# A change to a kernel

A Trainium2 kernel in raw Bass. Each change is traced through the code before it is run; then its result is given, and at the end why.

## The inputs

The reference program's inputs, by name, type and shape:

~~~text
x: float32 [4, 512, 256]
ctx_1024: float32 [4, 1024, 256]
L0_attn_Wq: float32 [256, 256]
L0_attn_bq: float32 [256]
L0_attn_Wk: float32 [256, 256]
L0_attn_bk: float32 [256]
L0_attn_Wv: float32 [256, 2048]
L0_attn_bv: float32 [2048]
L0_attn_gamma: float32 [256]
L0_attn_beta: float32 [256]
L0_xattn_Wq: float32 [256, 1024]
L0_xattn_Wk: float32 [256, 1024]
L0_xattn_Wv: float32 [256, 1024]
L0_xattn_Wo: float32 [1024, 256]
L0_ffn_router_w: float32 [8, 256]
L0_ffn_w1_w: float32 [8, 1024, 256]
L0_ffn_w1_b: float32 [8, 1024]
L0_ffn_w2_w: float32 [8, 256, 1024]
L0_ffn_w2_b: float32 [8, 256]
L0_ffn_wg_w: float32 [8, 1024, 256]
L0_ffn_wg_b: float32 [8, 1024]
L1_attn_W_qkv: float32 [256, 768]
L1_attn_qn_w: float32 [256]
L1_attn_kn_w: float32 [256]
L1_attn_W_out: float32 [256, 256]
L1_attn_b_out: float32 [256]
L1_xattn_Wv: float32 [16, 16]
L1_xattn_Wk: float32 [16, 16]
L1_xattn_Wq: float32 [16, 16]
L1_xattn_Wo: float32 [256, 256]
L1_xattn_bo: float32 [256]
L1_ffn_gate_w: float32 [16, 256]
L1_ffn_w_gate: float32 [16, 256, 128]
L1_ffn_w_up: float32 [16, 256, 128]
L1_ffn_w_down: float32 [16, 128, 256]
L1_ffn_sw_gate: float32 [256, 128]
L1_ffn_sw_up: float32 [256, 128]
L1_ffn_sw_down: float32 [128, 256]
~~~

## The kernel

This version passes the check below. Parts that the changes do not touch are left out, as marked.

~~~python
from contextlib import ExitStack
import numpy as np
import concourse.bass as bass
from concourse import mybir
F32 = mybir.dt.float32
F32R = mybir.dt.float32r
BF16 = mybir.dt.bfloat16
I32 = mybir.dt.int32
ALU = mybir.AluOpType
ACT = mybir.ActivationFunctionType
AX = mybir.AxisListType
P = 128
NT = 16
NB = 4
D = 256
S = 512
SX = 1024
# ... lines 18 to 20 left out
NBLK = (2 * NT * P + 8 * (BLK - 1)) // BLK
# ... lines 22 to 25 left out
    def wait_ge(self, sem, n):
        if n > self.met.get(sem.name, 0):
            self.met[sem.name] = n
            self.e.wait_ge(sem, n)
class Turns:
    def __init__(self, banks):
        self.banks, self.order, self.at = banks, [], {}
# ... lines 33 to 35 left out
    def bank(self, *use):
        return self.banks[self.at[use] % len(self.banks)]
# ... lines 38 to 40 left out
def program(nc, a, out):
    with ExitStack() as ctx:
        def sem(name):
            return ctx.enter_context(nc.semaphore(name))
# ... lines 45 to 47 left out
        def stage_sems(c, k, tag, names, skip=0):
            first = kept + k % 2 * set_n + skip
            assert skip + len(names.split()) <= set_n
            return {n: c.enter_context(nc.semaphore(f"{tag}_{n}", first + i)) for i, n in enumerate(names.split())}
# ... lines 52 to 59 left out
        def sbuf(c, name, shape, dt=F32):
            return c.enter_context(nc.sbuf_tensor(name, shape, dt))
# ... lines 62 to 65 left out
        PS = ctx.enter_context(nc.psum_tensor("PS", [P, 8, 512], F32))
        one_bank = [PS[:, i, :] for i in range(8)]
        x = sbuf(ctx, "x", [P, NT, D])
        xT = sbuf(ctx, "xT", [P, 2, NT * P])
# ... lines 70 to 91 left out
        def dve_norm(dve, j, b, dst=None):
# ... lines 93 to 98 left out
        def pe_turn(pe, j, b, h, bank, src=None):
# ... lines 100 to 107 left out
        def act_turn(act, j, b, h, bank, cols=None):
# ... lines 109 to 112 left out
            for k in range(2):
                if cols is None:
                    act.e.activation(o[:, k], v[:, k], ACT.Copy).then_inc(ln["xt"], 1)
                else:
                    act.e.activation(o[:, k], v[:, k], ACT.Identity, bias=cols[:, 1, k:k + 1],
                                     scale=cols[:, 0, k:k + 1]).then_inc(ln["xt"], 1)
        def attention(c, stage, tag, n, nh, nk, dvp, chunks, scale, group, n_out, zero, at, own):
# ... lines 120 to 122 left out
            T = nh * kt_n
# ... lines 124 to 126 left out
            KS = [sbuf(c, f"{tag}KS{i}", [P, len(chunks), nh, nk], F32R) for i in range(NBUF)]
            QS = [sbuf(c, f"{tag}QS{i}", [P, len(chunks), nh, S], F32R) for i in range(NBUF)]
            V = [sbuf(c, f"{tag}V{i}", [P, kt_n, nh // 2, 6 if wide_v else 5, dvp], F32R) for i in range(NBUF)]
# ... lines 130 to 134 left out
            Mx = [sbuf(c, f"{tag}Mx{i}", [P, nh, 4, halves]) for i in range(2)]
            Mq = [sbuf(c, f"{tag}Mq{i}", [P, 4, nh]) for i in range(2)]
            NMt = sbuf(c, f"{tag}NM", [32 + nh, S], F32R)
            NM = [NMt[0:nh, :], NMt[32:32 + nh, :]]
            stk, row = ([s[f"{w}{i}"] for i in range(k)] for w, k in (("stk", 3), ("row", 2)))
            n_stk, n_max = own["n_stk"], nh * 4 * halves
            ring = Turns(one_bank[0:3])
# ... lines 142 to 169 left out
            def pe_prog(pe):
                own["begin"]("pe", pe)
                for u, t in windows():
                    gt = u * T + t
                    if 0 <= u < n:
# ... lines 175 to 180 left out
                        for ci, (r0, r1) in enumerate(chunks):
                            rows = r1 if ci < last else 97
# ... lines 183 to 185 left out
                    for lag, src, low in ((LH, Ph, False), (LL, Pl, True)):
# ... lines 187 to 191 left out
                        ob = one_bank[6 + gh % 2]
# ... lines 193 to 213 left out
                    for name, v, i in side(u, t):
                        if name == "max":
                            h, qt, half = i // (4 * halves), i // halves % 4, i % halves
# ... lines 217 to 231 left out
            def act_prog(act):
                own["begin"]("act", act)
                for u, t in windows():
                    gt = u * T + t
                    if 0 <= u < n:
# ... lines 237 to 240 left out
                        bias = own["bias"](act, u, kt)
# ... lines 242 to 249 left out
                    if 0 <= gv < n * T and gv % kt_n == kt_n - 1:
                        v, h = gv // T, gv % T // kt_n
                        gh = v * nh + h
                        ob, rows = one_bank[6 + gh % 2], slice(dvp * h, dvp * h + dvp)
# ... lines 254 to 262 left out
            def dve_prog(dve):
                own["begin"]("dve", dve)
                dve.wait_ge(g["ident"], 16)
                for u, t in windows():
                    gt = u * T + t
# ... lines 268 to 274 left out
                    if not wide_v and 0 <= gv < n * T and gv % kt_n == kt_n - 1:
                        v, h = gv // T, gv % T // kt_n
                        gh, low, rows = v * nh + h, (0, 64)[h % 2], slice(32 * h, 32 * h + 32)
# ... lines 278 to 280 left out
                    for name, v, i in side(u, t):
                        if name == "max":
                            h, qt, half = i // (4 * halves), i // halves % 4, i % halves
# ... lines 284 to 287 left out
                                dve.e.tensor_reduce(o, bank, AX.X, ALU.max).then_inc(s["red"], 1)
# ... lines 289 to 302 left out
                            dve.e.tensor_scalar(NM[v % 2], ring.bank("turn", v, 0)[0:nh, :], -1.0, None,
                                                ALU.mult).then_inc(s["nm"], 1)
# ... lines 305 to 311 left out
                            dve.e.tensor_tensor(o, o, rr, ALU.mult).then_inc(s["rec"], 1)
                        else:
                            own["dve"](dve, k, name, v, i)
            def pool_prog(pool):
# ... lines 316 to 326 left out
                for u, t in windows():
                    gt = u * T + t
# ... lines 329 to 349 left out
        def l0_attention(c, w_x, cT_x):
# ... lines 351 to 356 left out
            wv = sbuf(c, "a_wv", [P, 2, 8 * D])
            bvb = sbuf(c, "a_bvb", [P, 8 * D])
            zt = sbuf(c, "zt", [P, NBLK * BLK * D // P // 16])
            ck = [sbuf(c, f"a_ck{i}", [P, S], F32R) for i in range(2)]
            cq = [sbuf(c, f"a_cq{i}", [P, S], F32R) for i in range(2)]
# ... lines 362 to 395 left out
            def pe(pe, k, name, u, i):
# ... lines 397 to 415 left out
                elif name == "ot" and hg:
                    half, g2 = i % 2, i // 2
# ... lines 418 to 426 left out
            def act(act, k, name, u, i):
                s, b, hg = k["s"], u // 2, u % 2
                if name in ("k", "q"):
                    dst, col, j = (ck, 3, 2 * u) if name == "k" else (cq, 2, 2 * u + 1)
# ... lines 431 to 433 left out
                    act.e.activation(dst[0][:], k["ring"].bank(name, u, i), ACT.Identity,
                                     bias=cols[:, col, hg:hg + 1]).then_inc(s["hi"], 1)
# ... lines 436 to 446 left out
            def dve(dve, k, name, u, i):
                s, b, hg = k["s"], u // 2, u % 2
                if name in ("klo", "qlo"):
                    dst, col, j = (ck, 3, 2 * u) if name == "klo" else (cq, 2, 2 * u + 1)
# ... lines 451 to 453 left out
                    dve.e.scalar_tensor_tensor(dst[1][:], k["ring"].bank(name[0], u, 0), cols[:, col, hg:hg + 1],
                                               dst[0][:].bitcast(F32), ALU.add, ALU.subtract).then_inc(s["lo"], 1)
# ... lines 456 to 458 left out
                    dve.e.tensor_tensor(vf[:], k["ring"].bank("v", u, 0).rearrange("p (t n) -> p t n", t=4),
                                        bvs[:, hg * P:(hg + 1) * P].unsqueeze(1).broadcast_to([P, 4, P]),
                                        ALU.add).then_inc(w["vb"], 1)
# ... lines 462 to 466 left out
                        dve.e.tensor_tensor(k["V"][u % 3][:, :, gg, 0:5:4, :], v[:, gg],
                                            k["V"][u % 3][:, :, gg, 1:4:2, :].bitcast(F32), ALU.subtract).then_inc(s["vlo"], 1)
                elif name == "ot" and hg:
                    half, g2 = i % 2, i // 2
# ... lines 471 to 476 left out
                        dve.e.tensor_tensor(xv, vw[:, :, gi, :], xv, ALU.add).then_inc(s["res"], 1)
# ... lines 478 to 505 left out
            def sp(sp, k, name, u, i):
                if name in ("klo", "qlo"):
                    s, src = k["s"], ck if name == "klo" else cq
                    dst, order = (k["KS"], (0, 0, 1)) if name == "klo" else (k["QS"], (0, 1, 0))
# ... lines 510 to 519 left out
            def put(t, *items):
                at.setdefault(t, []).extend(items)
# ... lines 522 to 540 left out
            once = {}
# ... lines 542 to 546 left out
            return attention(c, 0, "a", 8, 4, S, 32, [(0, 96)], 32 ** -0.5, 2, 2, False, at, dict(
                n_stk=24, n_vhi=2, n_zf=0, uses=uses, released=released, begin=begin, once=once, mask=None,
                bias=lambda act, u, kt: 0.0, pe=pe, act=act, dve=dve, pool=pool, sp=sp))
        def l0_cross(c, cT, w):
            wo = sbuf(c, "x_wo", [P, 8, D])
            ck = [sbuf(c, f"x_ck{i}", [P, SX], F32R) for i in range(2)]
            cq = [sbuf(c, f"x_cq{i}", [P, S], F32R) for i in range(2)]
            ind = sbuf(c, "x_ind", [P, 512], BF16)
            counts = sbuf(c, "x_sums", [P, 2, 8])
            ones = sbuf(c, "x_ones", [P, P], BF16)
# ... lines 557 to 643 left out
            def dve(dve, k, name, u, i):
# ... lines 645 to 649 left out
                elif name == "cnt" and hp == 0:
# ... lines 651 to 654 left out
                    dve.e.tensor_scalar(mb[b % 2][:, i * 512:(i + 1) * 512], k["ring"].bank("mb", u, i), 0.5, NEG,
                                        ALU.is_lt, ALU.mult).then_inc(xw["mb"], 1)
                    dve.e.tensor_copy(counts[:, :, i * 4:i * 4 + 4],
                                      k["ring"].bank("kb", u, i)[:, 0:8].rearrange("p (k q) -> p k q", k=2)).then_inc(xw["cnt"], 1)
                    if i == 1:
                        kv = kb[b % 2]
                        dve.wait_ge(xw["cnt"], 2 * b + 2)
                        dve.wait_ge(s["exp"], (u - 8) * k["T"])
                        dve.e.tensor_tensor(kv[:], counts[:, 0, :], counts[:, 1, :], ALU.add).then_inc(xw["kb"], 1)
                        dve.wait_ge(xw["kb"], 2 * b + 1)
                        dve.e.tensor_scalar(kv[:], kv[:], 0.5, NEG, ALU.is_lt, ALU.mult).then_inc(xw["kb"], 1)
                elif name in ("klo", "qlo"):
                    j = 3 * u + (i if name == "klo" else 2)
                    dve.wait_ge(s["hi"], j + 1)
                    if u > 0:
                        dve.wait_ge(k["stk"][(u - 1) % 3], 16 * 12 * ((u - 1) // 3 + 1))
                    r = slice(i * 512, i * 512 + 512)
                    hi, lo = (ck[0][:, r], ck[1][:, r]) if name == "klo" else (cq[0][:], cq[1][:])
                    dve.e.tensor_tensor(lo, k["ring"].bank(name[0], u, i), hi.bitcast(F32), ALU.subtract).then_inc(s["lo"], 1)
                elif name == "vlo":
                    dve.wait_ge(s["vhi"], 2 * u + i + 1)
                    dve.wait_ge(s["vl"], (u - 2) * k["T"])
                    v = k["ring"].bank("v", u, i).rearrange("p (q s c) -> p q s c", q=4, s=2)
                    vt = k["V"][u % 3][:, i * 4:i * 4 + 4, 0, :, :]
                    dve.e.tensor_tensor(vt[:, :, 3:6:2, :], v, vt[:, :, 0:3:2, :].bitcast(F32), ALU.subtract).then_inc(s["vlo"], 1)
                elif name == "wo" and hp % 2:
                    xv = x[:, 4 * b + i, :]
                    dve.wait_ge(s["ob"], 4 * (u // 2) + i + 1)
                    dve.e.tensor_tensor(xv, k["ring"].bank("wo", u, i)[:, 0:D], xv, ALU.add).then_inc(s["res"], 1)
                elif name == "st" and hp == 7:
                    dve.wait_ge(s["res"], 16 * (b + 1))
# ... lines 686 to 688 left out
            def mask(dve, s, u, i, half, bank, o):
                b = u // 8
                dve.wait_ge(xw["mb"], 2 * b + 2)
                dve.wait_ge(s["red"], 16 * u + i - 1)
                return dve.e.tensor_tensor_reduce(junk[i % 2][:], bank, mb[b % 2][:, half * 512:half * 512 + 512],
                                                  1.0, -3e38, ALU.add, ALU.max, o)
            def bias(act, u, kt):
# ... lines 696 to 700 left out
            def sp(sp, k, name, u, i):
                s = k["s"]
                if (name, i) in (("klo", 1), ("qlo", 0)):
                    key = name == "klo"
                    src, dst, order = (ck, k["KS"], (0, 0, 1)) if key else (cq, k["QS"], (0, 1, 0))
                    sp.wait_ge(s["lo"], 3 * u + (2 if key else 3))
                    sp.wait_ge(s["score"], (u - 2) * k["T"])
                    for h in range(2):
                        for (d, ch), j in zip(((0, 0), (64, 0), (0, 1)), order):
                            sp.e.dma_start(dst[u % 3][d:d + 64, ch, h, :].bitcast(F32),
                                           src[j][64 * h:64 * h + 64, :].bitcast(F32)).then_inc(k["stk"][u % 3], 16)
                elif (name, i) == ("vlo", 1):
                    sp.wait_ge(s["vm"], 2 * u + 2)
                    if u + 1 < k["n"]:
                        sp.e.dma_start(w[:], a["x_w"][(u + 1) % 8]).then_inc(xw["w"], 16)
                    if u % 8 == 7 and u // 8 + 1 < NB:
                        sp.e.dma_start(cT[:], a["ctxT"][u // 8 + 1]).then_inc(xw["c"], 16)
            at = {}
            def put(t, *items):
                at.setdefault(t, []).extend(items)
# ... lines 721 to 733 left out
            put(8, ("qlo", 2, 0))
# ... lines 735 to 738 left out
            for j in range(4):
                put(5 + j, ("rec", -1, j))
                put(7 + j, ("wo", -1, j))
            put(15, ("st", -1, 0))
            put(2, ("nr", -2, 0))
            put(14, ("tp", -2, 0))
            put(15, ("tp", -2, 1))
            return attention(c, 1, "x", 32, 2, SX, 64, [(0, 128), (0, 64)], 0.125, 2, 1, True, at, dict(
# ... lines 747 to 763 stand in the diff
            OT = [sbuf(c, f"y_OT{i}", [P, 4, S]) for i in range(2)]
            Mx = [sbuf(c, f"y_Mx{i}", [P, 4, 4, 2]) for i in range(2)]
            Mq = [sbuf(c, f"y_Mq{i}", [P, 4, 4]) for i in range(2)]
            NMt = sbuf(c, "y_NM", [36, S], F32R)
            NM = [NMt[0:4, :], NMt[32:36, :]]
            ring = Turns(one_bank[5:8])
            ob = one_bank[4]
            at = {t: [] for t in range(T)}
            for j in range(32):
                at[(j // 4 - 3) % T].append(("max", 2 if j < 12 else 1, j))
# ... lines 774 to 799 stand in the diff
            def side(u, t):
# ... lines 801 to 807 stand in the diff
                        o.append((name, v, i))
                return o
            for u, t in windows():
                for name, v, i in side(u, t):
                    if name in ("max", "turn", "k", "q", "v", "wo"):
                        ring.add(name, v, i)
                    elif name == "tp":
                        ring.add("tp", 20 + v // 4, i)
            def take(pe, *use):
                prev = ring.before(*use)
                if prev is not None:
                    name, v, i = prev
                    if name == "max":
                        pe.wait_ge(s["red"], 32 * v + i + 1)
# ... lines 822 to 828 stand in the diff
                        pe.wait_ge(s["res"], 4 * (v // 4) + i + 1)
                    elif name == "tp":
# ... lines 831 to 839 stand in the diff
            def values(pe, gv):
                if not 0 <= gv < n * T:
                    return
                v, kt = gv // T, gv % T
                if kt == 0:
                    pe.wait_ge(s["ev"], v)
                    pe.wait_ge(s["vc"], 2 * (v // 2) + 2)
                    pe.wait_ge(s["one"], 2)
                for h in range(4):
                    pe.wait_ge(s["exp"], 2 * gv + h // 2 + 1)
# ... lines 850 to 872 stand in the diff
                        values(pe, gt - 1)
# ... lines 874 to 885 stand in the diff
                            pe.wait_ge(s["mq"], v + 1)
                            for qt in range(4):
                                m = pe.e.transpose(bank[0:4, qt * P:(qt + 1) * P], Mq[v % 2][:, qt, :], ident[:])
# ... lines 889 to 903 stand in the diff
                                                start=True, stop=True)
                            m.then_inc(s["vm"], 1)
                        elif name == "wo":
                            bank = take(pe, "wo", v, j)
                            pe.wait_ge(s["mul"], v + 1)
                            for kk in range(4):
                                m = pe.e.matmul(bank[:, 0:D], OT[b % 2][:, kk, j * P:(j + 1) * P], wo[:, kk, :],
                                                start=kk == 0, stop=kk == 3)
                            m.then_inc(s["ob"], 1)
                        elif name == "tp":
                            pe_turn(pe, 20 + b, b, j, take(pe, "tp", 20 + b, j))
                        if at_i == halfway[0]:
                            values(pe, gt - 1)
            def act_prog(act):
                begin(act)
                for u, t in windows():
# ... lines 920 to 943 stand in the diff
                            act.wait_ge(s[f"den{v % 2}"], 16 * (v // 2))
                            act.e.activation(E[v % 2][:], ob, ACT.Copy).then_inc(s["ev"], 1)
                        elif name == "tp":
                            act_turn(act, 20 + v // 4, v // 4, j, ring.bank("tp", 20 + v // 4, j))
            def dve_prog(dve):
# ... lines 949 to 977 stand in the diff
                        elif name == "res":
                            xv = x[:, 4 * b + j, :]
                            dve.wait_ge(s["xb"], b + 1)
                            dve.wait_ge(s["ob"], 4 * b + j + 1)
                            dve.e.tensor_tensor(xv, ring.bank("wo", v, j)[:, 0:D], xv, ALU.add).then_inc(s["res"], 1)
                        elif name == "st":
                            dve.wait_ge(s["res"], 4 * (b + 1))
                            dve_stats(dve, 20 + b, b)
                        elif name == "nr":
                            dve_norm(dve, 20 + b, b)
            def pool_prog(pool):
# ... lines 989 to 998 stand in the diff
                            b = v // 4
# ... lines 1000 to 1005 stand in the diff
                            pool.wait_ge(s["ob"], 4 * (v // 4 - 1))
                            pool.e.tensor_tensor(OT[v // 4 % 2][:, v % 4, :], E[v % 2][:], R[v % 2][:], ALU.mult).then_inc(s["mul"], 1)
                        elif name == "st":
                            pool_rstd(pool, 20 + v // 4)
            def sp_prog(sp):
# ... lines 1011 to 1031 stand in the diff
                            sp.wait_ge(s[f"dc{v % 2}"], 16 * (v // 2))
                            sp.e.dma_start(yd[v % 2], E[v % 2][16:P:32, :]).then_inc(s[f"den{v % 2}"], 16)
                            sp.wait_ge(s[f"den{v % 2}"], 16 * (v // 2 + 1))
                            sp.wait_ge(s[f"dr{v % 2}"], 16 * (v // 2))
                            sp.e.dma_start(C[v % 2][:], yd[v % 2].rearrange("h (a n) -> (h a) n", n=16)).then_inc(s[f"dc{v % 2}"], 16)
                        elif name == "rec":
                            sp.wait_ge(s["rec"], v + 1)
                            sp.wait_ge(s[f"rb{v % 2}"], 16 * 4 * (v // 2))
                            sp.e.dma_start(yr[v % 2].rearrange("h (a n) -> (h a) n", n=16), C[v % 2][:]).then_inc(s[f"dr{v % 2}"], 16)
                            sp.wait_ge(s[f"dr{v % 2}"], 16 * (v // 2 + 1))
# ... lines 1042 to 1050 stand in the diff
            for t in range(NT):
                for k in range(2):
                    m = pe.e.matmul(bank[:, t * ne:(t + 1) * ne], xT[:, k, t * P:(t + 1) * P], w[:, k, :],
                                    start=k == 0, stop=k == 1)
            m.then_inc(done, 1)
        def l0_experts(c, wl, wy, posi, gab):
# ... lines 1057 to 1073 left out
            red = sbuf(c, "m_red", [P, 3, NT])
            M = sbuf(c, "m_M", [P, NT, 8])
# ... lines 1076 to 1084 left out
            thr, earlier, turn = cst[:, 0:8], cst[:, 8:72].rearrange("p (e f) -> p e f", e=8), cst[:, 72:72 + NBLK]
# ... lines 1086 to 1103 left out
            def pe_turned(pe, j):
                pe_take(pe, a_block(j))
                pe.wait_ge(m[f"xb{j % 3}"], 16 * (j // 3 + 1))
# ... lines 1107 to 1165 left out
            def act_prog(act):
# ... lines 1167 to 1169 left out
                act.e.activation(p8, p8, ACT.Exp).then_inc(m["pe"], 1)
                act.e.dma_start(wl["w"][:], a["l_w"]).then_inc(lw["w"], 16)
                act.e.dma_start(wl["wo"][:], a["l_wo"]).then_inc(lw["w"], 16)
                act.e.dma_start(wl["bd"][:], a["l_bd"]).then_inc(lw["w"], 16)
# ... lines 1174 to 1179 stand in the diff
                    act.wait_ge(m["gtp"], q + 1)
                    act.e.activation(gT[:, 4 * q:4 * q + 4, :], A[a_bias(q, 0) % 2][0:8, :].rearrange("p (t n) -> p t n", t=4),
                                     ACT.Copy).then_inc(m["gT"], 1)
                def yb(j):
                    for i in range(2):
# ... lines 1185 to 1187 left out
                        act.e.activation(YB[j % 2][:, i, :], V2[n % 2][:, 0:D], ACT.Copy).then_inc(m["y"], 1)
                for j in range(NBLK):
                    act.wait_ge(m[f"fb{j % 3}"], 16 * (j // 3 + 1))
                    for f in range(8):
# ... lines 1192 to 1194 left out
                        act.e.activation(G[n % 3][:], T2[n % 2][:, 0, 0:BLK], ACT.Gelu, bias=FB[j % 3][:, 0, f:f + 1]).then_inc(m["g"], 1)
# ... lines 1196 to 1198 left out
            def dve_prog(dve):
# ... lines 1200 to 1209 left out
                v.tensor_tensor(p8, lg, wide(red[:, 0, :], 8), ALU.subtract).then_inc(m["lg"], 1)
# ... lines 1211 to 1224 left out
                v.tensor_tensor(gates[:], M[:], p8, ALU.mult).then_inc(m["gate"], 1)
                src = M
                for r, sh in enumerate((1, 2, 4, 8)):
                    o = Mc[r % 2]
                    v.tensor_copy(o[:, 0:sh, :], src[:, 0:sh, :]).then_inc(m["scan"], 1)
                    v.tensor_tensor(o[:, sh:, :], src[:, sh:, :], src[:, 0:NT - sh, :], ALU.add).then_inc(m["scan"], 1)
                    dve.wait_ge(m["scan"], 2 * r + 2)
                    src = o
                v.tensor_tensor(low[:], src[:], M[:], ALU.subtract).then_inc(m["scan"], 1)
# ... lines 1234 to 1330 left out
        def l1_linear(c, wl, posi, gab):
            wqkv, wout, qkw, bo, bd = (wl[n] for n in ("w", "wo", "qkw", "bo", "bd"))
# ... lines 1333 to 1339 left out
            rec = sbuf(c, "l_rec", [P, 2, 2, 8])
# ... lines 1341 to 1375 left out
            order = [(0, False), (1, False), (2, False), (0, True), (3, False), (1, True), (2, True), (3, True)]
# ... lines 1377 to 1551 left out
                        dve.e.tensor_tensor(x[:, t, :], x[:, t, :], bo[:], ALU.add).then_inc(l["xb"], 1)
# ... lines 1553 to 1587 left out
        def l1_experts(c):
# ... lines 1589 to 1686 left out
            def dve_prog(dve):
# ... lines 1688 to 1706 left out
                v.tensor_tensor(sc[:], A[1][:, 0:NT * NE].rearrange("p (t e) -> p t e", e=NE),
                                xr[:].unsqueeze(2).broadcast_to([P, NT, NE]), ALU.mult).then_inc(s["lg"], 1)
# ... lines 1709 to 1725 left out
                def down(n):
                    e_, nb = steps[n]
                    for i in range(2):
                        dve.wait_ge(s["down"], 2 * n + i + 1)
                        for j in range(2):
                            t = 4 * nb + 2 * i + j
                            src = V2[(2 * n + i) % 2][:, j * D:(j + 1) * D]
                            dve.wait_ge(s["acc"], 16 * e_ - 15 + t)
                            if e_ < NE:
                                v.scalar_tensor_tensor(x[:, t, :], src, comb[:, t, e_:e_ + 1], x[:, t, :],
                                                       ALU.mult, ALU.add).then_inc(s["acc"], 1)
                            else:
                                v.tensor_tensor(x[:, t, :], src, x[:, t, :], ALU.add).then_inc(s["acc"], 1)
                dve.wait_ge(s["xsq"], NT)
                for n in range(len(steps)):
                    dve.wait_ge(s["g"], n + 1)
                    dve.wait_ge(s["down"], 2 * (n - 2))
                    v.tensor_tensor(H[n % 3][:], T2[n % 2][:, 1, :], G[n % 2][:], ALU.mult).then_inc(s["h"], 1)
# ... lines 1744 to 1750 left out
            def pool_prog(pool):
                begin(pool)
                def split_expert(e_):
                    pool.wait_ge(s["wh"], e_ + 1)
                    pool.wait_ge(s["up"], 4 * (e_ - 1))
                    pool.e.tensor_tensor(WP[e_ % 2][1][:], WG[e_ % 3][:], WP[e_ % 2][0][:].bitcast(F32),
                                         ALU.subtract).then_inc(s["wl"], 1)
                split_expert(0)
                pool.wait_ge(g["half"], 1)
# ... lines 1760 to 1767 left out
            def sp_prog(sp):
# ... lines 1769 to 1778 left out
                sp.wait_ge(s["o"], 16 * NB)
            return pe_prog, act_prog, dve_prog, pool_prog, sp_prog
        xw = sems("xp", "w c wo ones ind cm mb cnt kb")
        yw = sems("yp", "w c0 c1 bo xb")
# ... lines 1783 to 1785 left out
        with ExitStack() as c1:
            cT_x = sbuf(c1, "x_cT0", [P, 2, SX])
            w_x = sbuf(c1, "x_w", [P, 2, 3, P])
            with ExitStack() as c0:
                stages.append(l0_attention(c0, w_x, cT_x))
# ... lines 1791 to 1797 stand in the diff
                                                             ("bo", [P, D]), ("bd", [P, P + 8]))}
                m = stage_sems(c2, 2, "m", "rw cst rt lg pe chain M gate scan pm own pos posi gtp gT b2m b2x xtp xt up g h down y "
                                           "xb0 xb1 xb2 fb0 fb1 fb2 w0 w1 w2 v0 v1 v2 ys0 ys1")
                posi = sbuf(c2, "m_posi", [P, NT, 2], I32)
                gab = sbuf(c2, "m_gab", [P, 2, NT])
                with ExitStack() as c0:
                    stages.append(l0_experts(c0, wl, wy, posi, gab))
                with ExitStack() as c0:
                    stages.append(l1_linear(c0, wl, posi, gab))
            with ExitStack() as c0:
                stages.append(l1_cross(c0, wy))
# ... lines 1809 to 1836 left out
def layouts(i):
# ... lines 1838 to 1846 left out
    inter = lambda w: w.reshape(D, 64, 16).transpose(0, 2, 1).reshape(2, P, 8, P).transpose(2, 1, 0, 3)
    o["x_w"] = np.stack([wq, inter(f("L0_xattn_Wk")), inter(f("L0_xattn_Wv"))], 3)
    o["x_wo"] = kt(f("L0_xattn_Wo"))
    o["m_rw"] = kt(f("L0_ffn_router_w").T)
    up = lambda w: w.transpose(0, 2, 1).reshape(8, 2, P, 1024).transpose(0, 2, 1, 3)
    o["m_w1"] = np.stack([up(f("L0_ffn_wg_w")), up(f("L0_ffn_w1_w"))], 3)
    o["m_w2"] = f("L0_ffn_w2_w").transpose(0, 2, 1).reshape(8, 8, P, D).transpose(0, 2, 1, 3)
    o["m_fb"] = np.stack([f("L0_ffn_wg_b").reshape(8, 8, P), f("L0_ffn_w1_b").reshape(8, 8, P)], 1).transpose(0, 3, 1, 2)
    o["m_cst"] = np.concatenate([np.arange(8) * BLK, np.tril(np.ones((8, 8)), -1).ravel(), np.arange(NBLK)]).astype(np.float32)
    o["m_tri"] = np.stack([np.triu(np.ones((P, P), np.float32), 1), np.ones((P, P), np.float32)], 1)
    o["m_b2"] = f("L0_ffn_w2_b")
    o["l_w"], o["l_wo"] = kt(f("L1_attn_W_qkv")), kt(f("L1_attn_W_out"))
    o["l_qkw"] = np.concatenate([f("L1_attn_qn_w"), f("L1_attn_kn_w")])
# ... lines 1860 to 1872 stand in the diff
    o["y_bo"] = f("L1_xattn_bo")
    o["n_gw"] = f("L1_ffn_gate_w")
    ex = lambda w, s: np.concatenate([f(w), f(s)[None]], 0).reshape(17, 2, P, P).transpose(0, 2, 1, 3)
    o["n_w1"] = np.stack([ex("L1_ffn_w_gate", "L1_ffn_sw_gate"), ex("L1_ffn_w_up", "L1_ffn_sw_up")], 3)
    o["n_w2"] = np.concatenate([f("L1_ffn_w_down"), f("L1_ffn_sw_down")[None]], 0)
    return {k: np.ascontiguousarray(v) for k, v in o.items()}
# ... lines 1879 to 1890 left out
~~~

## The check

Each version is built for the chip and then run in the instruction-level simulator with its race detector on. The run must end, and the outputs must be finite and agree with the reference within bounds. A version can fail by a data race, a semaphore race, a deadlock, NaN or inf, wrong values, a read of memory that it has not written, or a refusal by the build. The simulator fills memory that was never written with NaN and refuses most reads of bytes that still belong to an earlier tile.

## Change 1, to the kernel above

~~~diff
--- before.py
+++ after.py
@@ -747,17 +747,16 @@
                 n_stk=12, n_vhi=2, n_zf=9, uses=uses, released=released, begin=begin, once={}, mask=mask, bias=bias,
                 pe=pe, act=act, dve=dve, pool=pool, sp=sp))
         def l1_cross(c, wy):
-            wo, bo, wqk, wv = wy["wo"], wy["bo"], wy["wqk"], wy["wv"]
+            wo, bo, wqk, wv, kone = wy["wo"], wy["bo"], wy["wqk"], wy["wv"], wy["kone"]
             cT = [wy["c0"], wy["c1"]]
-            n, T, NB3, scale = 16, 8, 3, 1.0 / 16
-            s = stage_sems(c, 4, "y", "proj hi lo vm vc one max red mq turn nm score exp pv ev rec mul ob res xb "
-                                      "stk0 stk1 stk2 row0 row1 den0 den1 dc0 dc1 dr0 dr1 rb0 rb1")
-            KS = [sbuf(c, f"y_KS{i}", [P, 4, SX], F32R) for i in range(NB3)]
-            QS = [sbuf(c, f"y_QS{i}", [P, 4, S], F32R) for i in range(NB3)]
+            n, T, NBK, scale = 16, 8, 3, 1.0 / 16
+            s = stage_sems(c, 4, "y", "proj hi cf lo vm vc one max red mq turn nm score exp pv ev rec mul ob res xb "
+                                      "row0 row1 den0 den1 dc0 dc1 dr0 dr1 rb0 rb1")
+            K = [[sbuf(c, f"y_K{i}{j}", [P, SX], F32R) for j in range(2)] for i in range(NBK)]
+            Q = [[sbuf(c, f"y_Q{i}{j}", [P, S], F32R) for j in range(2)] for i in range(NBK)]
+            F = [sbuf(c, f"y_F{i}", [P, S]) for i in range(3)]
             V = [sbuf(c, f"y_V{i}", [P, 8, 8, 32]) for i in range(2)]
             Pt = [sbuf(c, f"y_P{i}", [P, 2, S]) for i in range(4)]
-            ck = [sbuf(c, f"y_ck{i}", [P, SX], F32R) for i in range(2)]
-            cq = [sbuf(c, f"y_cq{i}", [P, S], F32R) for i in range(2)]
             E = [sbuf(c, f"y_E{i}", [P, S]) for i in range(2)]
             C = [sbuf(c, f"y_C{i}", [P, 16]) for i in range(2)]
             R = [sbuf(c, f"y_R{i}", [P, S]) for i in range(2)]
@@ -774,26 +773,22 @@
             def put(t, i, *item):
                 at[t].insert(i, item)
             put(5, 0, "mq", 1, 0)
-            put(5, 1, "turn", 1, 0)
-            put(5, 4, "nm", 1, 0)
-            put(6, 0, "k", 3, 0)
-            put(6, 3, "klo", 3, 0)
-            put(7, 0, "k", 3, 1)
-            put(7, 3, "klo", 3, 1)
+            put(5, 3, "turn", 1, 0)
             put(0, 0, "ev", -1, 0)
-            put(0, 1, "q", 2, 0)
-            put(0, 4, "qlo", 2, 0)
-            put(1, 0, "v", 2, 0)
-            put(2, 0, "v", 2, 1)
+            put(1, 0, "k", 2, 0)
+            put(2, 0, "k", 2, 1)
+            put(3, 0, "q", 2, 0)
+            put(4, 0, "v", 2, 0)
+            put(5, 3, "v", 2, 1)
             put(3, 0, "rec", -1, 0)
             put(5, 0, "mul", -1, 0)
             for j in range(4):
                 put(6 + j // 2, 3 * (j % 2), "wo", -1, j)
-                put(6 + j // 2, 3 * (j % 2) + 2, "res", -1, j)
+                put(6 + j // 2, 3 * (j % 2) + 3, "res", -1, j)
             put(0, 8, "st", -2, 0)
             put(1, 8, "nr", -2, 0)
             put(2, 0, "tp", -2, 0)
-            put(3, 0, "tp", -2, 1)
+            put(4, 0, "tp", -2, 1)
             put(0, 0, "xb", 0, 0)
             def windows():
                 return [(u, t) for u in range(-3, n + 2) for t in range(T)]
@@ -801,7 +796,7 @@
                 o = []
                 for name, du, i in at[t]:
                     v = u + du
-                    once = name in ("k", "klo", "q", "qlo", "v") and v % 2
+                    once = name == "v" and v % 2
                     last = name in ("wo", "res", "st", "nr", "tp") and v % 4 != 3
                     first = name == "xb" and v % 4
                     if 0 <= v < n and not (once or last or first):
@@ -822,7 +817,7 @@
                     elif name == "turn":
                         pe.wait_ge(s["nm"], v + 1)
                     elif name in ("k", "q"):
-                        pe.wait_ge(s["lo"], 3 * (v // 2) + (i + 1 if name == "k" else 3))
+                        pe.wait_ge(s["cf"], 3 * v + (i + 1 if name == "k" else 3))
                     elif name == "v":
                         pe.wait_ge(s["vc"], 2 * (v // 2) + i + 1)
                     elif name == "wo":
@@ -831,9 +826,7 @@
                         pe.wait_ge(ln["xt"], 4 * v + 2 * i + 2)
                 return ring.bank(*use)
             def max_of(j):
-                return j // 16, j // 4 % 4, j // 2 % 2, j % 2
-            def stacked(u):
-                return s[f"stk{u // 2 % NB3}"], 16 * 48 * (u // 2 // NB3 + 1)
+                return j // 8, j // 4 % 2, j % 4
             def begin(e, clears=False):
                 enter(e, 4, clears)
                 e.wait_ge(ln["xt"], 4 * 20)
@@ -850,23 +843,26 @@
                     m = pe.e.matmul(ob[32 * h:32 * h + 32, :], V[v // 2 % 2][:, kt, v % 2 * 4 + h, :],
                                     Pt[(2 * gv + h // 2) % 4][:, h % 2, :], start=kt == 0, stop=kt == T - 1)
                 m.then_inc(s["pv"], 1)
+            def scores(pe, gt):
+                u, t = gt // T, gt % T
+                if not 0 <= u < n:
+                    return
+                Ku, Qu = K[u % NBK], Q[u % NBK]
+                if t == 0:
+                    pe.wait_ge(s["lo"], 3 * (u + 1))
+                    pe.wait_ge(s[f"row{u % 2}"], 16 * 4 * (u // 2 + 1))
+                for pp in range(2):
+                    pe.wait_ge(s["exp"], 2 * gt + pp - 1)
+                for i, (k, q, rows) in enumerate(((0, 0, 17), (0, 1, 16), (1, 0, 16))):
+                    for h in range(4):
+                        r = slice(32 * h, 32 * h + rows)
+                        m = pe.e.matmul(one_bank[h], Ku[k][r, t * P:(t + 1) * P], Qu[q][r, :], start=i == 0, stop=i == 2)
+                m.then_inc(s["score"], 1)
             def pe_prog(pe):
                 begin(pe)
                 for u, t in windows():
                     gt = u * T + t
-                    if 0 <= u < n:
-                        i, g0 = u // 2 % NB3, u % 2 * 2
-                        if t == 0:
-                            pe.wait_ge(*stacked(u))
-                            pe.wait_ge(s[f"row{u % 2}"], 16 * 4 * (u // 2 + 1))
-                            pe.wait_ge(g["kone"], 16 * 12)
-                        for pp in range(2):
-                            pe.wait_ge(s["exp"], 2 * gt + pp - 1)
-                            for h in range(2):
-                                r = slice(64 * h, 64 * h + 49)
-                                m = pe.e.matmul(one_bank[2 * pp + h], KS[i][r, g0 + pp, t * P:(t + 1) * P],
-                                                QS[i][r, g0 + pp, :], start=True, stop=True)
-                            m.then_inc(s["score"], 1)
+                    scores(pe, gt)
                     todo = side(u, t)
                     halfway = [i for i, w in enumerate(todo) if w[0] == "max"][1:2] or [len(todo) - 1]
                     if not todo:
@@ -874,12 +870,11 @@
                     for at_i, (name, v, j) in enumerate(todo):
                         b, hf = v // 4, v // 2 % 2
                         if name == "max":
-                            pp, qt, half, h = max_of(j)
-                            i, r = v // 2 % NB3, slice(64 * h, 64 * h + 48)
+                            qt, half, h = max_of(j)
+                            r = slice(32 * h, 32 * h + 16)
                             bank = take(pe, "max", v, j)
-                            pe.wait_ge(*stacked(v))
-                            pe.e.matmul(bank, QS[i][r, v % 2 * 2 + pp, qt * P:(qt + 1) * P],
-                                        KS[i][r, v % 2 * 2 + pp, half * 512:(half + 1) * 512],
+                            pe.wait_ge(s["hi"], 3 * (v + 1))
+                            pe.e.matmul(bank, Q[v % NBK][0][r, qt * P:(qt + 1) * P], K[v % NBK][0][r, half * 512:(half + 1) * 512],
                                         start=True, stop=True).then_inc(s["max"], 1)
                         elif name == "turn":
                             bank = take(pe, "turn", v, j)
@@ -889,15 +884,17 @@
                             m.then_inc(s["turn"], 1)
                         elif name == "k":
                             bank = take(pe, "k", v, j)
-                            pe.wait_ge(yw["w"], 48)
+                            pe.wait_ge(yw["w"], 64)
                             pe.wait_ge(yw[f"c{hf}"], 16 * (b + 1))
-                            pe.e.matmul(bank, wqk[:, 1, :], cT[hf][:, j * 512:(j + 1) * 512],
+                            pe.e.matmul(bank, wqk[:, 1, v % 2, :], cT[hf][:, j * 512:(j + 1) * 512],
                                         start=True, stop=True).then_inc(s["proj"], 1)
                         elif name == "q":
                             bank = take(pe, "q", v, j)
-                            pe.e.matmul(bank, wqk[:, 0, :], xT[:, hf, b * S:(b + 1) * S], start=True, stop=True).then_inc(s["proj"], 1)
+                            pe.e.matmul(bank, wqk[:, 0, v % 2, :], xT[:, hf, b * S:(b + 1) * S], start=True, stop=True).then_inc(s["proj"], 1)
                         elif name == "v":
                             bank = take(pe, "v", v, j)
+                            pe.wait_ge(yw["w"], 64)
+                            pe.wait_ge(yw[f"c{hf}"], 16 * (b + 1))
                             for q in range(4):
                                 kt = 4 * j + q
                                 m = pe.e.matmul(bank[:, q * P:(q + 1) * P], cT[hf][:, kt * P:(kt + 1) * P], wv[:],
@@ -920,24 +917,30 @@
                     gt = u * T + t
                     if 0 <= u < n:
                         act.wait_ge(s["pv"], gt - 1)
+                        act.wait_ge(s["score"], gt + 1)
                         for pp in range(2):
-                            act.wait_ge(s["score"], 2 * gt + pp + 1)
                             act.e.activation(Pt[(2 * gt + pp) % 4][:], PS[:, 2 * pp:2 * pp + 2, :], ACT.Exp,
                                              scale=scale).then_inc(s["exp"], 1)
                     for name, v, j in side(u, t):
-                        U = v // 2
                         if name in ("k", "q"):
-                            act.wait_ge(s["proj"], 3 * U + (j + 1 if name == "k" else 3))
-                            if U > 0:
-                                act.wait_ge(*stacked(v - 2))
-                            o = ck[0][:, j * 512:(j + 1) * 512] if name == "k" else cq[0][:]
-                            act.e.activation(o, ring.bank(name, v, j), ACT.Copy).then_inc(s["hi"], 1)
+                            p = 3 * v + (j if name == "k" else 2)
+                            r = slice(j * 512, j * 512 + 512)
+                            act.wait_ge(s["proj"], p + 1)
+                            act.wait_ge(s["score"], T * (v - NBK + 1))
+                            o, bias = (K[v % NBK][0][:, r], kone[:, 0:1]) if name == "k" else (Q[v % NBK][0][:], 0.0)
+                            act.e.activation(o, ring.bank(name, v, j), ACT.Identity, bias=bias).then_inc(s["hi"], 1)
+                            act.wait_ge(s["lo"], p - 2)
+                            act.e.activation(F[p % 3][:], ring.bank(name, v, j), ACT.Copy).then_inc(s["cf"], 1)
                         elif name == "v":
-                            act.wait_ge(s["vm"], 2 * U + j + 1)
-                            act.wait_ge(s["pv"], 2 * T * (U - 1))
-                            act.e.activation(V[U % 2][:, 4 * j:4 * j + 4, :, 0:16],
+                            act.wait_ge(s["vm"], 2 * (v // 2) + j + 1)
+                            act.wait_ge(s["pv"], 2 * T * (v // 2 - 1))
+                            act.e.activation(V[v // 2 % 2][:, 4 * j:4 * j + 4, :, 0:16],
                                              ring.bank("v", v, j).rearrange("p (t h c) -> p t h c", t=4, h=8),
                                              ACT.Copy).then_inc(s["vc"], 1)
+                        elif name == "turn":
+                            act.wait_ge(s["turn"], v + 1)
+                            act.wait_ge(s[f"row{v % 2}"], 16 * 4 * (v // 2))
+                            act.e.activation(NM[v % 2], ring.bank("turn", v, 0)[0:4, :], ACT.Copy, scale=-1.0).then_inc(s["nm"], 1)
                         elif name == "ev":
                             act.wait_ge(s["pv"], T * (v + 1))
                             act.wait_ge(s["mul"], v - 1)
@@ -949,29 +952,17 @@
                 begin(dve)
                 for u, t in windows():
                     for name, v, j in side(u, t):
-                        U, b = v // 2, v // 4
+                        b = v // 4
                         if name == "max":
-                            pp, qt, half, h = max_of(j)
+                            qt, half, h = max_of(j)
                             dve.wait_ge(s["max"], 32 * v + j + 1)
-                            dve.e.tensor_reduce(Mx[v % 2][:, 2 * pp + h, qt, half:half + 1], ring.bank("max", v, j), AX.X,
+                            dve.e.tensor_reduce(Mx[v % 2][:, h, qt, half:half + 1], ring.bank("max", v, j), AX.X,
                                                 ALU.max).then_inc(s["red"], 1)
                         elif name == "mq":
                             dve.wait_ge(s["red"], 32 * (v + 1))
                             dve.wait_ge(s["turn"], v - 1)
                             dve.e.tensor_reduce(Mq[v % 2][:].rearrange("p q h -> p h q"), Mx[v % 2][:], AX.X,
                                                 ALU.max).then_inc(s["mq"], 1)
-                        elif name == "nm":
-                            dve.wait_ge(s["turn"], v + 1)
-                            dve.wait_ge(s[f"row{v % 2}"], 16 * 4 * (v // 2))
-                            dve.e.tensor_scalar(NM[v % 2], ring.bank("turn", v, 0)[0:4, :], -1.0, None,
-                                                ALU.mult).then_inc(s["nm"], 1)
-                        elif name in ("klo", "qlo"):
-                            dve.wait_ge(s["hi"], 3 * U + (j + 1 if name == "klo" else 3))
-                            if U > 0:
-                                dve.wait_ge(*stacked(v - 2))
-                            r = slice(j * 512, j * 512 + 512)
-                            hi, lo = (ck[0][:, r], ck[1][:, r]) if name == "klo" else (cq[0][:], cq[1][:])
-                            dve.e.tensor_tensor(lo, ring.bank(name[0], v, j), hi.bitcast(F32), ALU.subtract).then_inc(s["lo"], 1)
                         elif name == "rec":
                             dve.wait_ge(s[f"dc{v % 2}"], 16 * (v // 2 + 1))
                             dve.e.reciprocal(C[v % 2][:], C[v % 2][:]).then_inc(s["rec"], 1)
@@ -989,10 +980,6 @@
                 begin(pool)
                 for i in range(2):
                     pool.e.memset(V[i][:, :, :, 16:32], 1.0).then_inc(s["one"], 1)
-                for i in range(NB3):
-                    for h in range(2):
-                        pool.e.dma_start(KS[i][64 * h + 48:64 * h + 49, :, :],
-                                         a["ones"].rearrange("o (h n) -> o h n", h=4)).then_inc(g["kone"], 16)
                 for u, t in windows():
                     for name, v, j in side(u, t):
                         if name == "xb":
@@ -1000,6 +987,14 @@
                             pool.wait_ge(yw["bo"], 16)
                             xv = x[:, 4 * b:4 * b + 4, :]
                             pool.e.tensor_tensor(xv, xv, bo[:].unsqueeze(1).broadcast_to([P, 4, D]), ALU.add).then_inc(s["xb"], 1)
+                        elif name in ("k", "q"):
+                            p = 3 * v + (j if name == "k" else 2)
+                            r = slice(j * 512, j * 512 + 512)
+                            w = K[v % NBK] if name == "k" else Q[v % NBK]
+                            pool.wait_ge(s["hi"], p + 1)
+                            pool.wait_ge(s["cf"], p + 1)
+                            pool.wait_ge(s["score"], T * (v - NBK + 1))
+                            pool.e.tensor_tensor(w[1][:, r], F[p % 3][:], w[0][:, r].bitcast(F32), ALU.subtract).then_inc(s["lo"], 1)
                         elif name == "mul":
                             pool.wait_ge(s[f"rb{v % 2}"], 16 * 4 * (v // 2 + 1))
                             pool.wait_ge(s["ev"], v + 1)
@@ -1011,21 +1006,11 @@
                 begin(sp, True)
                 for u, t in windows():
                     for name, v, j in side(u, t):
-                        U = v // 2
-                        if (name, j) in (("klo", 1), ("qlo", 0)):
-                            key = name == "klo"
-                            src, dst, order = (ck, KS, (0, 0, 1)) if key else (cq, QS, (0, 1, 0))
-                            sp.wait_ge(s["lo"], 3 * U + (2 if key else 3))
-                            sp.wait_ge(s["score"], 4 * T * (U - NB3 + 1))
-                            for h in range(8):
-                                for d, k in enumerate(order):
-                                    p0 = 64 * (h % 2) + 16 * d
-                                    sp.e.dma_start(dst[U % NB3][p0:p0 + 16, h // 2, :].bitcast(F32),
-                                                   src[k][16 * h:16 * h + 16, :].bitcast(F32)).then_inc(s[f"stk{U % NB3}"], 16)
-                        elif name == "nm":
+                        if name == "turn":
                             sp.wait_ge(s["nm"], v + 1)
+                            sp.wait_ge(s["lo"], 3 * (v + 1))
                             for h in range(4):
-                                sp.e.dma_start(QS[U % NB3][64 * (h % 2) + 48:64 * (h % 2) + 49, v % 2 * 2 + h // 2, :].bitcast(F32),
+                                sp.e.dma_start(Q[v % NBK][0][32 * h + 16:32 * h + 17, :].bitcast(F32),
                                                NM[v % 2][h:h + 1, :].bitcast(F32)).then_inc(s[f"row{v % 2}"], 16)
                         elif name == "ev":
                             sp.wait_ge(s["ev"], v + 1)
@@ -1042,9 +1027,10 @@
                             sp.wait_ge(s["mul"], v - 1)
                             for h in range(4):
                                 sp.e.dma_start(R[v % 2][32 * h:32 * h + 32, :], yr[v % 2][h].partition_broadcast(32)).then_inc(s[f"rb{v % 2}"], 16)
-                        elif (name, j) == ("v", 1) and v // 4 + 1 < NB:
+                        elif name == "k" and j == 1 and v % 4 in (1, 3) and v // 4 + 1 < NB:
                             hf = v // 2 % 2
-                            sp.wait_ge(s["vm"], 2 * U + 2)
+                            sp.wait_ge(s["vm"], 2 * (v // 2) + 2)
+                            sp.wait_ge(s["proj"], 3 * v + 2)
                             sp.e.dma_start(cT[hf][:], a["ctxT"][v // 4 + 1][:, hf, :]).then_inc(yw[f"c{hf}"], 16)
             return pe_prog, act_prog, dve_prog, pool_prog, sp_prog
         def pe_router(pe, bank, w, ne, done):
@@ -1174,6 +1160,7 @@
                 act.e.dma_start(wy["wo"][:], a["y_wo"]).then_inc(yw["w"], 16)
                 act.e.dma_start(wy["wqk"][:], a["y_wqk"]).then_inc(yw["w"], 16)
                 act.e.dma_start(wy["wv"][:], a["y_wv"]).then_inc(yw["w"], 16)
+                act.e.dma_start(wy["kone"][:], a["y_kone"]).then_inc(yw["w"], 16)
                 for hf in range(2):
                     act.e.dma_start(wy[f"c{hf}"][:], a["ctxT"][0][:, hf, :]).then_inc(yw[f"c{hf}"], 16)
                 for q in range(4):
@@ -1791,7 +1778,7 @@
             with ExitStack() as c0:
                 stages.append(l0_cross(c0, cT_x, w_x))
         with ExitStack() as c1:
-            wy = {n: sbuf(c1, f"y_{n}", sh) for n, sh in (("wo", [P, 4, D]), ("bo", [P, D]), ("wqk", [P, 2, P]), ("wv", [P, P]),
+            wy = {n: sbuf(c1, f"y_{n}", sh) for n, sh in (("wo", [P, 4, D]), ("bo", [P, D]), ("wqk", [P, 2, 2, P]), ("wv", [P, P]), ("kone", [P, 1]),
                                                          ("c0", [P, SX]), ("c1", [P, SX]))}
             with ExitStack() as c2:
                 wl = {n: sbuf(c2, f"l_{n}", sh) for n, sh in (("w", [P, 2, 768]), ("wo", [P, 2, D]), ("qkw", [P, 512]),
@@ -1860,13 +1847,15 @@
     o["l_bo"] = f("L1_attn_b_out")
     eye8 = np.kron(np.eye(8, dtype=np.float32), np.ones((16, 1), np.float32))
     o["l_bd"] = np.concatenate([np.repeat(eye8, 16, 1), eye8], 1)
-    blk = np.zeros((3, 8, 16, 8, 16), np.float32)
+    blk = np.zeros((8, 16, 2, 8, 32), np.float32)
+    wv = np.zeros((8, 16, 8, 16), np.float32)
     for h in range(8):
-        blk[0, h, :, h, :] = f("L1_xattn_Wq").T
-        blk[1, h, :, h, :] = f("L1_xattn_Wk").T
-        blk[2, h, :, h, :] = f("L1_xattn_Wv").T
-    o["y_wqk"] = blk[0:2].reshape(2, P, P).transpose(1, 0, 2)
-    o["y_wv"] = blk[2].reshape(P, P)
+        blk[h, :, 0, h, 0:16] = f("L1_xattn_Wq").T
+        blk[h, :, 1, h, 0:16] = f("L1_xattn_Wk").T
+        wv[h, :, h, :] = f("L1_xattn_Wv").T
+    o["y_wqk"] = blk.reshape(P, 2, 2, P)
+    o["y_wv"] = wv.reshape(P, P)
+    o["y_kone"] = (np.arange(P) % 32 == 16).astype(np.float32).reshape(P, 1)
     wo = np.zeros((16, 32, D), np.float32)
     wo[:, 0:16, :] = f("L1_xattn_Wo").T.reshape(16, 16, D)
     o["y_wo"] = kt(wo.reshape(512, D))
~~~

### Trace

1. Hunks in order.
 - Setup: `kone` added; `KS`, `QS`, `ck`, `cq` become `K`, `Q` (3 slots, a hi and a lo tile each) and `F` (3 slots). Semaphore `cf` is added and `stk0..2` dropped.
 - Schedule: `klo`, `qlo`, `nm` vanish; `k` and `q` run for every v; `turn`, `v`, `res`, `tp` move.
 - `take` releases k/q banks on `cf`; `max_of` has three indices; `scores` issues 12 matmuls and one increment.
 - PE max, k, q, v; ACT hi, F copy and `turn`; DVE loses lo and nm; Pool loses the ones DMAs and gains lo; SP loses stacking and gets new guards for the row and `c` DMAs.
 - Load of `kone`, weight layouts, `wy` shapes.

2. Names and semaphore room. The old list holds 20+13 = 33 names; the new one holds 21+10 = 31, so the assert in `stage_sems` is not approached. `stacked`, `NB3` and `U` have no reader left in the printed lines. `g["kone"]` loses six increments together with its 16*12 wait; the printed lines show no other wait on it. Space in stage 4: K 24 KiB + Q 12 + F 6 = 42 KiB, against 48+24+8+4 = 84 KiB. `wy` grows by 1 KiB plus 4 bytes, which also lies under `l0_experts` and `l1_linear`; their totals are left out and the growth is small.

3. Who writes `kone` before ACT reads it as `bias=kone[:, 0:1]`? The load increments `yw["w"]`, making four DMAs, and PE does `pe.wait_ge(yw["w"], 64)` before the first k matmul. 64 is the full count, which the Trainium skill's DMA page requires before data is taken as landed. ACT waits `proj`, so the order reaches it through PE. The declaration of `a["y_kone"]` is in left-out lines; `layouts` supplies it with shape (128, 1).

4. Layout. `blk` is (8,16,2,8,32), reshaped to [128,2,2,128]; group v%2 holds heads 4g+h at partitions 32h..32h+15, matching `V[..., v % 2 * 4 + h, :]`. Columns 16..31 have zero weights, so partition 32h+16 of K is 0+1 = 1 (`arange % 32 == 16`), and of Q is 0 until the row DMA. `scores` uses 17 rows for hi·hi, then 16 each for the cross terms. Lo's row 16 of K is 0-1 = -1; is it ever read? Both cross terms stop at row 16, so no.

5. Scores and row tiles. Operands start at 0, 32, 64, 96, which the tensor-engine page lists as row tile positions. Head h always writes `one_bank[h]`, so two row tiles never share a bank there. Each bank has one start (i==0) and two accumulations, with no other group in that bank. The increment sits on the last matmul; that page says matmuls complete in program order, so it covers all twelve. Reuse: for gt the waits reach exp 2gt, both halves of gt-1. ACT waits score gt+1 and `pv` gt-1, freeing Pt slot (2gt)%4 from gt-2.

6. K/Q slots. For v=3, ACT writes slot 0 after score ≥ 8*(3-2) = 8, all of head 0. Head 0's maxima precede its scores on PE. Pool's read of head 0's hi is covered by PE's `lo` ≥ 3 and the row DMA by `row0` ≥ 64. For v=15 the value is 104, heads 0 to 12. Pool's lo write has the same wait.

7. F. p = 3v+j for k, 3v+2 for q. At p=3, ACT waits `lo` ≥ 1, Pool's subtraction for p=0; at p=47, lo ≥ 45. Pool waits hi and cf ≥ p+1. Its operands are SBUF only, legal for GpSimd; the output is [128,512] against F [128,512], also for q with r = 0:512. Bank release on `cf` 3v+i+1, or 3v+3 for q, follows both ACT reads, since cf is on the second.

8. Does the row DMA collide with Pool reading Q row 16? SP now waits `lo` ≥ 3(v+1) besides `nm`, closing it. Maxima read rows 0..15 only. ACT's rewrite of NM[v%2] waits `row` 64*(v//2), so v=2 waits 64, the four DMAs of v=0.

9. Schedule by hand. t=5 becomes mul, mq, m0, m1, v, turn, m2, m3. Ring of three: with v present, v follows m31, turn follows m0, m2 follows m1, m3 follows v. ACT serves v then turn, after its exp; DVE does mq before m0. Nothing waits backward. t=6 is wo0, m4, m5, wo1, res0, m6, res1, m7: wo1 takes wo0's bank and waits res0. DVE reaches res0 after m4 and m5, both issued before wo1, so no cycle. t=7 opens with wo2 on wo1's bank; res1 comes after m6, also issued already.

10. Prologue and longer cycles. k of v=0 comes at u=-2, t=1,2; q at t=3; max from t=5, waiting hi ≥ 3. Turn 0 is at u=-1, t=5, and scores start at u=0 after `row0`. SP's ev and rec at t=0 and 3 come before turn at t=5; rec depends on DVE's t=3 and ACT's ev, which needs PE's `values(gt - 1)` after the second max of t=0. Pool's `mul` at t=5 waits `rb` from SP's t=3, and PE's wo follows at t=6. ACT's k wait at window u is score ≥ 8u, already issued. The tp pair at t=2 and t=4 follows nr at t=1.

11. V and cT. V pair p is written at u=2p-2, with pv ≥ 16(p-1), met by PE's values at (u,0). For v=1, SP reloads c0 after vm ≥ 2 and proj ≥ 5: v's matmuls and k of head 1, the last readers of that half in the batch. v=3 does the same for c1; PE waits c0 ≥ 32 for v=4.

12. Values. Maxima now use hi·hi only. The same shift enters numerator and denominator, so a small difference cancels. Mx indices h, qt, half cover 4*4*2 = 32, and Mq row h goes to Q partition 32h+16. ACT's NM write to partitions 32..35 from PSUM 0..3 starts on a quadrant.

13. Forecast. No suspicion survived. The riskiest new access is the row DMA into Q[v%3][0] beside Pool's lo read and later ACT's rewrite; `sp.wait_ge(s["lo"], 3 * (v + 1))` and the score wait close it. What remains are left-out space totals and declarations. A pass is expected.

Verdict before the run: it passes the check (chance of passing: 82 in 100).

### Result

The version passed the check. It also gave the right result on a Trainium2 chip.

## Why change 1 passed

A near version deadlocked:

~~~text
DeadlockException: Deadlock detected!
simulate(): machine quiescent with 32 timeline(s) still parked — deadlock:
  core 0 I-10849: parked on SemWait { wait: SyncWait { sync_type: semaphore, id: 159, ant_name: Some("y_vc"), wait_mode: sem_ge_imm, wait_value: Some(5), wait_reg: None }, receive_overhead_ns: 29 }
  core 0 I-20538: parked on SemWait { wait: SyncWait { sync_type: semaphore, id: 168, ant_name: Some("y_pv"), wait_mode: sem_ge_imm, wait_value: Some(16), wait_reg: None }, receive_overhead_ns: 8 }
[cut]
~~~

From that version to this one:

~~~diff
--- before.py
+++ after.py
@@ -779,6 +779,6 @@
             put(2, 0, "k", 2, 1)
             put(3, 0, "q", 2, 0)
-            put(6, 0, "v", 3, 0)
-            put(7, 0, "v", 3, 1)
+            put(4, 0, "v", 2, 0)
+            put(5, 3, "v", 2, 1)
             put(3, 0, "rec", -1, 0)
             put(5, 0, "mul", -1, 0)
~~~

It holds because V's projections sit in windows where their buffer has already been drained. `put(4, 0, "v", 2, 0)` and `put(5, 3, "v", 2, 1)` run head v at u = v-2. Before ACT rewrites `V[v // 2 % 2]` it waits `pv` for `2 * T * (v // 2 - 1)`. For v=4 that is 16, at u=2, t=4. PE issues the sixteenth group, `values(pe, gt - 1)` with gt=16, at u=2, t=0, so no wait points forward.

The near version had `put(6, 0, "v", 3, 0)`: v=4 then falls at u=1, t=6, where gt=14. ACT stops for `pv` 16. By code, PE can have issued at most 14 groups there, and only the next two windows issue the missing two, one each. PE meanwhile needs the bank back: `take` waits `2 * (v // 2) + i + 1`, which is 5 for v=4, i=0.

The message shows both, `y_vc` 5 and `y_pv` 16. It names no engines. An odd `vc` target comes only from `take`; the parked use is likely that of the maximum m6 in the same window, three ring uses later. The `pv` wait is likely ACT's V guard.

The rule comes from the code: engines run their streams in order, so a wait must be met by something already issued or independent of it. The chip result is a pass too.

The trace in hindsight. The forecast was right. Step 11 decided it: "V pair p is written at u=2p-2, with pv ≥ 16(p-1), met by PE's values at (u,0)". For p=2 that gives u=2 and pv 16, exactly the margin the near version lost. Step 9 treats the ring order around the moved v, and its lists recount correctly. Step 13 named the row DMA as riskiest; its guards do close it, but the near run points to the V schedule instead. Steps 2 and 3 left the space totals and the declaration of `y_kone` to unprinted lines; the successful build and run settle both.

To carry over. When a software-pipelined schedule moves a projection into a double-buffered tile, compute for the first reuse which window issues the last reader, and check that it precedes the window in which the writer waits for it.
